# A change to a kernel

A Trainium2 kernel in Tile. Each change is traced through the code before it is run; then its result is given, and at the end why.

## The kernel

This version passes the check below. Parts that the changes do not touch are left out, as marked.

~~~python
from contextlib import ExitStack
import concourse.bass as bass
import concourse.tile as tile
from concourse import mybir
from concourse.bass import ds
from concourse.masks import make_identity
from concourse._compat import with_exitstack
F32 = mybir.dt.float32
BF16 = mybir.dt.bfloat16
I32 = mybir.dt.int32
AF = mybir.ActivationFunctionType
ALU = mybir.AluOpType
AX = mybir.AxisListType
PSUM = bass.MemoryType.PSUM
DRAM = bass.MemoryType.DRAM
P = 128
# ... lines 17 to 19 left out
SB = 4
NC = 4
# ... lines 22 to 25 left out
def blocks_and_slots(n, lam):
    import math
    tail, p, below = [], math.exp(-lam), 0.0
    for d in range(int(20 * lam) + 60):
        tail.append(max(1.0 - below, 0.0))
        below += p
        p *= lam / (d + 1)
    low = bins_of_degrees(lam)
    def most(mean):
        return mean + 4.0 * math.sqrt(mean) + 1.0
    many = next(d for d in range(low + 1, len(tail)) if most(n * tail[d]) <= P)
    assert many - low < BINS
    deepest = max(d for d in range(len(tail)) if n * tail[d] >= 5e-4)
    of_class = [n / NC * ((1.0 if d <= low else tail[d]) - tail[many]) for d in range(many)]
    own = int((of_class[0] - 4.0 * math.sqrt(of_class[0])) // P)
    def beyond(mean, dev, room):
        u = (mean - room) / dev
        at, up = math.exp(-u * u / 2) / math.sqrt(2 * math.pi), (1 + math.erf(u / 2 ** 0.5)) / 2
        m = dev * (u * up + at)
        return m, math.sqrt(max(dev * dev * ((u * u + 1) * up + u * at) - m * m, 0.0))
    left = []
    for mean in of_class:
        m, dev = beyond(mean, math.sqrt(mean), own * P)
        some = 1.0 if m > 1e-3 else 0.0
        one = NC * m + 4.0 * math.sqrt(NC) * dev + some
        m, dev = beyond(own * P, math.sqrt(mean), mean)
        share = mean * NC / n
        two = (mean * NC + 4.0 * math.sqrt(n * share * max(1 - share, 0.0) + 1.0) - NC * own * P
               + NC * m + 4.0 * math.sqrt(NC) * dev + 1.0)
        left.append(min(one, two) if some else one)
    rest = -(-int(n - NC * own * P - n * tail[many] + 4.0 * math.sqrt(n * tail[many]) + 1.0) // P)
    def slots(counts, b):
# ... lines 58 to 63 stand in the diff
    tc: tile.TileContext,
    x: bass.AP,
    src: bass.AP,
    dst: bass.AP,
    etype: bass.AP,
    ntype: bass.AP,
    Wk: bass.AP,
    Wq: bass.AP,
    Wv: bass.AP,
    Wa: bass.AP,
    Watt: bass.AP,
    Wmsg: bass.AP,
    pri: bass.AP,
    skip: bass.AP,
    ln_g: bass.AP,
    ln_b: bass.AP,
    ff_w: bass.AP,
    ff_b: bass.AP,
    out: bass.AP,
):
    nc = tc.nc
    N, D = out.shape
    NP = x.shape[0]
    NT = NP // P
    EC = src.shape[1]
    NCH = EC // J
    L, TY, _, _ = Wk.shape
    _, H, RT, HS, _ = Watt.shape
    HP = H // 2
    TG = RT // 16
    TC = TY // NC
    LOW = bins_of_degrees(P * EC / N)
    MANY, CB, own_slots, top_slots, rest_slots = blocks_and_slots(N, P * EC / N)
    KB = own_slots * NC + top_slots + rest_slots
    NB = len(KB)
    TOP0 = NC * CB * P
    REST0 = TOP0 + P
    RB = len(rest_slots)
    NR = NB * P
# ... lines 103 to 110 stand in the diff
    tabs = [dram.tile([NP * RT, 2 * D], F32, name=f"tab{l}") for l in range(L)]
    kvs = dram.tile([PAD, 1], I32, name="kvs")
    typed = dram.tile([NB, P], BF16, name="typed")
    xrd = dram.tile([NR, D], F32, name="xrd")
    hrd = dram.tile([NR, D], F32, name="hrd")
    qrd = [dram.tile([NR, D], F32, name=f"qrd{l}") for l in range(L)]
    ident = keep.tile([P, P], F32, name="ident")
    make_identity(nc, ident)
    ell = keep.tile([P, KS], I32, name="ell")
    neg = keep.tile([P, KS], F32, name="neg")
    degr = keep.tile([P, NB], F32, name="degr")
    nonempty = keep.tile([P, NB], F32, name="nonempty")
    start = keep.tile([P, NB], I32, name="start")
    node = keep.tile([P, NB], I32, name="node")
    row2 = keep.tile([P, TG, NB], I32, name="row2")
    alpha = keep.tile([P, L, NB], F32, name="alpha")
    beta = keep.tile([P, L, NB], F32, name="beta")
    over = keep.tile([1, 1], I32, name="over")
    deepest = keep.tile([1, 1], I32, name="deepest")
    wkqv = wts.tile([P, 3, TY, D], F32, name="wkqv")
    wq0 = wts.tile([P, TY, D], F32, name="wq0")
    wa = wts.tile([P, TY, D], F32, name="wa")
# ... lines 133 to 140 left out
    def load_typed(to, w):
        nc.scalar.dma_start(to, w.rearrange("t d o -> d t o"))
    def load_edge_weights(l):
        nc.vector.memset(bdk, 0.0)
        nc.vector.memset(bdv, 0.0)
        for h in range(H):
            s = slice(h * HS, (h + 1) * HS)
# ... lines 148 to 171 left out
    def superblocks(n):
        k = -(-n // SB)
        for c in range(k):
            yield n * c // k, n * (c + 1) // k - n * c // k
    def rows(ap, i0, k):
        return ap[i0 * P:(i0 + k) * P, :].rearrange("(i p) d -> p i d", p=P)
    def masked(pool, types, ntb, hT, n):
        for t in types:
            xm = pool.tile([P, SB * P], F32, name="xm", bufs=TC)
            nc.vector.scalar_tensor_tensor(xm[:, :n], ntb[:, :n], float(t), hT[:, :n],
                                           op0=ALU.is_equal, op1=ALU.mult)
            yield t, xm
    def typed_linear(pool, types, ntb, hT, n, outs):
        types = list(types)
        for t, xm in masked(pool, types, ntb, hT, n):
            for ps, w in outs:
                nc.tensor.matmul(ps[:, :n], w[:, t, :], xm[:, :n],
                                 start=(t == types[0]), stop=(t == types[-1]))
    def transposed(nps, src_of, k):
        tr = nps.tile([P, SB * P], F32, name="nb")
        for i in range(k):
            nc.tensor.transpose(tr[:, i * P:(i + 1) * P], src_of(i), ident)
        return tr
    def table_block(pool, ps_pool, kT, vT, i, share, bufs, store, w=1):
        for tg in range(TG):
            tt = slice(tg * 16, (tg + 1) * 16)
            st = pool.tile([P, 16, 2 * D], F32, name="st", bufs=bufs)
            for half, (yT, bd) in enumerate(((kT, bdk), (vT, bdv))):
                for hp in range(0, HP, w):
                    pt = ps_pool.tile([P, w, SB * P], F32, name="tb").rearrange(
                        "p b (t c) -> p b t c", t=16)
                    for b in range(w):
                        s = slice((hp + b) * 2 * HS, (hp + b + 1) * 2 * HS)
                        nc.tensor.matmul(pt[:, b], yT[s, i * P:(i + 1) * P], bd[s, tt, :],
                                         start=True, stop=True)
                    c0 = half * D + hp * 2 * HS
                    to = st[:, :, c0:c0 + w * 2 * HS].rearrange("p t (b c) -> p b t c", b=w)
                    if hp in share:
                        nc.vector.tensor_copy(to, pt)
                    else:
                        nc.scalar.copy(to, pt)
                yield
            store(tg, st)
    prep = ctx.enter_context(ExitStack())
    pp = prep.enter_context(tc.tile_pool(name="prep", bufs=1))
    pp2 = prep.enter_context(tc.tile_pool(name="prep2", bufs=2))
    pps = prep.enter_context(tc.tile_pool(name="prep_ps", bufs=1, space=PSUM))
    dsti = pp.tile([P, EC], I32, name="dsti")
    srci = pp.tile([P, EC], I32, name="srci")
    eti = pp.tile([P, EC], I32, name="eti")
# ... lines 222 to 232 stand in the diff
    rowi = pp.tile([P, 1], I32, name="rowi")
    nc.gpsimd.iota(rowi, pattern=[[0, 1]], base=0, channel_multiplier=1)
    nodef = pp.tile([P, NT], F32, name="nodef")
    nc.gpsimd.iota(nodef, pattern=[[P, NT]], base=0, channel_multiplier=1,
                   allow_small_or_imprecise_dtypes=True)
    colf = pp.tile([P, P], F32, name="colf")
    nc.vector.tensor_copy(colf, coli)
    rowf = pp.tile([P, 1], F32, name="rowf")
    nc.vector.tensor_copy(rowf, rowi)
    ones = pp.tile([P, P], F32, name="ones")
    nc.vector.memset(ones, 1.0)
    colb = pp.tile([P, P], BF16, name="colb")
    nc.vector.tensor_copy(colb, colf)
    below = pp.tile([P, P], F32, name="below")
# ... lines 247 to 252 stand in the diff
    nc.vector.tensor_tensor(falls[:, EC - 1:], dsti[:, EC - 1:], nxt, op=ALU.is_gt)
    nfalls = pp.tile([P, 1], F32, name="nfalls")
    nc.vector.tensor_reduce(nfalls, falls, axis=AX.X, op=ALU.add)
    nf_ps = pps.tile([1, 1], F32, name="ps")
    nc.tensor.matmul(nf_ps, nfalls, ones[:, 0:1], start=True, stop=True)
    nfi = pp.tile([1, 1], I32, name="nfi")
# ... lines 259 to 265 stand in the diff
        nc.vector.tensor_single_scalar(hii, dsti, 7, op=ALU.arith_shift_right)
        nc.vector.tensor_copy(lob, loi)
        nc.vector.tensor_copy(hib, hii)
        deg_ps = pps.tile([P, NT], F32, name="ps")
        for c in range(NCH):
            cols = slice(c * J, (c + 1) * J)
            ol = pp2.tile([P, J, P], BF16, name="ol")
            oh = pp2.tile([P, J, NT], BF16, name="oh")
            nc.vector.tensor_tensor(ol, lob[:, cols].unsqueeze(2).to_broadcast([P, J, P]),
                                    colb.unsqueeze(1).to_broadcast([P, J, P]), op=ALU.is_equal)
            yield "degrees"
            nc.vector.tensor_tensor(oh, hib[:, cols].unsqueeze(2).to_broadcast([P, J, NT]),
                                    colb[:, :NT].unsqueeze(1).to_broadcast([P, J, NT]),
                                    op=ALU.is_equal)
            for j in range(J):
                nc.tensor.matmul(deg_ps, ol[:, j, :], oh[:, j, :],
                                 start=(c == 0 and j == 0), stop=(c == NCH - 1 and j == J - 1))
            yield "degrees"
        yield
        deg = pp.tile([P, NT], F32, name="deg")
        nc.vector.tensor_copy(deg, deg_ps)
        tot_ps = pps.tile([P, NT], F32, name="ps")
        nc.tensor.matmul(tot_ps, ones, deg, start=True, stop=True)
        tot = pp.tile([P, NT], F32, name="tot")
        yield
        nc.vector.tensor_copy(tot, tot_ps)
        pre_ps = pps.tile([P, NT], F32, name="ps")
        nc.tensor.matmul(pre_ps, above, deg, start=True, stop=True)
        ptr = pp.tile([P, NT], F32, name="ptr")
        yield
        nc.vector.tensor_tensor_scan(ptr, ones[:, :NT], tot, 0.0, op0=ALU.mult, op1=ALU.add)
        nc.vector.tensor_tensor(ptr, ptr, tot, op=ALU.subtract)
        nc.vector.tensor_tensor(ptr, ptr, pre_ps, op=ALU.add)
        got.append((deg, ptr))
        yield
    unsorted = nc.values_load(nfi[0:1, 0:1], min_val=0, max_val=P * EC)
    cnt = dram.tile([NP + P, 1], I32, name="cnt")
    order = dram.tile([P * EC, 2], I32, name="order")
    with tc.If(unsorted > 0):
        found = []
        for _ in degrees(found):
# ... lines 307 to 311 left out
        with tc.For_i(0, EC, 1) as j:
# ... lines 313 to 317 left out
            c0 = pp.tile([P, 1], I32, name="c0")
            nc.gpsimd.indirect_dma_start(
                out=c0, out_offset=None, in_=cnt[:],
                in_offset=bass.IndirectOffsetOnAxis(ap=pair[:, 0:1], axis=0))
            dr_ps = pps.tile([P, P], F32, name="ps")
            nc.tensor.transpose(dr_ps, df.to_broadcast([P, P]), ident)
            same = pp.tile([P, P], F32, name="same")
            nc.vector.tensor_scalar(same, dr_ps, df, None, op0=ALU.is_equal)
# ... lines 326 to 328 left out
            nc.vector.tensor_reduce(n_same, same, axis=AX.X, op=ALU.add)
            n_prior = pp.tile([P, 1], F32, name="n_prior")
            nc.vector.tensor_reduce(n_prior, prior, axis=AX.X, op=ALU.add)
            c0f = pp.tile([P, 1], F32, name="c0f")
            nc.vector.tensor_copy(c0f, c0)
            pos = pp.tile([P, 1], I32, name="pos")
            nc.vector.tensor_tensor(pos, n_prior, c0f, op=ALU.add)
            c1 = pp.tile([P, 1], I32, name="c1")
            nc.vector.tensor_tensor(c1, n_same, c0f, op=ALU.add)
            last = pp.tile([P, 1], F32, name="last")
            nc.vector.tensor_scalar(last, n_prior, 1.0, n_same, op0=ALU.add, op1=ALU.is_equal)
            spare = pp.tile([P, 1], F32, name="spare")
            nc.vector.tensor_scalar(spare, rowf, float(NP), None, op0=ALU.add)
            nc.vector.tensor_tensor(df, df, spare, op=ALU.subtract)
            nc.vector.tensor_tensor(df, df, last, op=ALU.mult)
            to = pp.tile([P, 1], I32, name="to")
            nc.vector.tensor_tensor(to, df, spare, op=ALU.add)
            nc.gpsimd.indirect_dma_start(
                out=cnt[:], out_offset=bass.IndirectOffsetOnAxis(ap=to[:, 0:1], axis=0),
                in_=c1, in_offset=None)
            nc.gpsimd.indirect_dma_start(
                out=order[:], out_offset=bass.IndirectOffsetOnAxis(ap=pos[:, 0:1], axis=0),
                in_=pair, in_offset=None)
        both = pp.tile([P, EC, 2], I32, name="both")
        nc.sync.dma_start(both, order.rearrange("(p j) c -> p j c", p=P))
        nc.vector.tensor_copy(dsti, both[:, :, 0])
        nc.vector.tensor_copy(kvi, both[:, :, 1])
    nc.sync.dma_start(kvs[:P * EC, 0].rearrange("(p j) -> p j", p=P), kvi)
    zrow = pp.tile([P, 1], I32, name="zrow")
    nc.vector.memset(zrow, 0)
    nc.sync.dma_start(kvs[P * EC:, :], zrow)
    zeros = pp.tile([P, 2 * D], F32, name="zeros")
    nc.vector.memset(zeros, 0.0)
# ... lines 362 to 371 stand in the diff
            deg, ptr = found[0]
            real = pp.tile([P, NT], F32, name="real")
            nc.vector.tensor_scalar(real, nodef, float(N), None, op0=ALU.is_lt)
            nc.vector.tensor_tensor(deg, deg, real, op=ALU.mult)
            clsi = pp.tile([P, NT], I32, name="clsi")
            nc.vector.tensor_single_scalar(clsi, nti, TC.bit_length() - 1,
                                           op=ALU.arith_shift_right)
            key = pp.tile([P, NT], F32, name="key")
            nc.vector.tensor_scalar(key, deg, float(LOW), 0.0, op0=ALU.subtract, op1=ALU.max)
            nc.vector.tensor_scalar(key, key, float(BINS - 1), float(BINS - 1),
                                    op0=ALU.min, op1=ALU.subtract)
            nc.vector.scalar_tensor_tensor(key, clsi, float(BINS), key,
                                           op0=ALU.mult, op1=ALU.subtract)
            none = pp.tile([P, NT], F32, name="none")
            nc.vector.tensor_scalar(none, real, -1.0, -float(NR + P), op0=ALU.add, op1=ALU.mult)
            nc.vector.tensor_tensor(key, key, none, op=ALU.add)
            def keys_of(i0, k):
                oc = pp2.tile([P, SB, P], F32, name="oc")
                nc.vector.tensor_tensor(
                    oc[:, :k], key[:, i0:i0 + k].unsqueeze(2).to_broadcast([P, k, P]),
                    colf.unsqueeze(1).to_broadcast([P, k, P]), op=ALU.is_equal)
                return oc
            hist_ps = pps.tile([P, NT], F32, name="ps")
            for i0, k in superblocks(NT):
                oc = keys_of(i0, k)
                for i in range(k):
                    nc.tensor.matmul(hist_ps[:, i0 + i:i0 + i + 1], oc[:, i, :], ones[:, 0:1],
# ... lines 399 to 401 left out
            hist = pp.tile([P, NT], F32, name="hist")
            nc.vector.tensor_copy(hist, hist_ps)
            tot = pp.tile([P, 1], F32, name="ctot")
            nc.vector.tensor_reduce(tot, hist, axis=AX.X, op=ALU.add)
            same = pp.tile([P, P], F32, name="sameclass")
            sh = BINS.bit_length() - 1
            cc = pp.tile([P, 2, P], I32, name="cc")
# ... lines 409 to 433 left out
            suf_ps = pps.tile([P, 1], F32, name="ps")
# ... lines 435 to 445 left out
            pre_ps = pps.tile([P, 2], F32, name="ps")
# ... lines 447 to 450 left out
            sum_ps = pps.tile([P, 2], F32, name="ps")
# ... lines 452 to 460 left out
            shift_ps = pps.tile([P, P], F32, name="ps")
# ... lines 462 to 480 left out
            for i0, k in superblocks(NT):
                oc = keys_of(i0, k)
                c_ps = pps.tile([P, SB, P], F32, name="ps")
# ... lines 484 to 489 left out
                to = pp2.tile([P, SB, P], F32, name="rl", bufs=1)
# ... lines 491 to 516 left out
            say_ps = pps.tile([P, 4, NB], F32, name="ps")
            for i0, k in superblocks(NT):
                sl = slice(i0, i0 + k)
# ... lines 520 to 542 left out
            nc.vector.tensor_scalar(gap, meta[:, 0], 0.0, float(NP + 1),
                                    op0=ALU.is_equal, op1=ALU.mult)
            nc.vector.tensor_tensor(meta[:, 0], meta[:, 0], gap, op=ALU.add)
            nc.vector.tensor_scalar(node, meta[:, 0], -1.0, None, op0=ALU.add)
            for tg in range(TG):
                nc.vector.tensor_scalar(row2[:, tg], meta[:, 0], float(TG), float(tg - TG),
                                        op0=ALU.mult, op1=ALU.add)
            some = pp.tile([P, NB], I32, name="some")
            nc.vector.tensor_scalar(some, meta[:, 0], -1.0, float(NP - 1),
                                    op0=ALU.add, op1=ALU.min)
            ty_ps = pps.tile([NB, P], F32, name="ps")
            nc.tensor.transpose(ty_ps, meta[:, 3], ident)
            yield
            tyr = pp.tile([NB, P], BF16, name="tyr")
            nc.vector.tensor_copy(tyr, ty_ps)
            nc.sync.dma_start(typed, tyr)
            yield "gathers"
            for i0, k in superblocks(NB):
                for b in range(i0, i0 + k):
                    nc.gpsimd.indirect_dma_start(
                        out=ell[:, KO[b]:KO[b] + KB[b]], out_offset=None, in_=kvs[:],
                        in_offset=bass.IndirectOffsetOnAxis(ap=start[:, b:b + 1], axis=0))
                    nc.vector.tensor_scalar(neg[:, KO[b]:KO[b] + KB[b]], colf[:, :KB[b]],
                                            degr[:, b:b + 1], -BIG, op0=ALU.is_ge, op1=ALU.mult)
                yield "gathers"
                xr = tp.tile([P, SB, D], F32, name="xr")
                for i in range(k):
                    nc.gpsimd.indirect_dma_start(
                        out=xr[:, i, :], out_offset=None, in_=x,
                        in_offset=bass.IndirectOffsetOnAxis(ap=some[:, i0 + i:i0 + i + 1], axis=0))
                nc.gpsimd.dma_start(rows(xrd, i0, k), xr[:, :k])
                yield "gathers"
            yield "done"
            onehot = pp.tile([P, NB, TY], F32, name="onehot", tag="both")
            nc.vector.tensor_tensor(onehot, meta[:, 3].unsqueeze(2).to_broadcast([P, NB, TY]),
                                    colf[:, :TY].unsqueeze(1).to_broadcast([P, NB, TY]),
                                    op=ALU.is_equal)
            for l in range(L):
# ... lines 581 to 587 stand in the diff
                nc.vector.tensor_scalar(beta[:, l], alpha[:, l], -1.0, 1.0,
                                        op0=ALU.mult, op1=ALU.add)
                nc.vector.tensor_scalar(alpha[:, l], alpha[:, l], 0.5, None, op0=ALU.mult)
                yield
            room = pp.tile([P, NB], F32, name="room")
            for b in range(NB):
                nc.vector.memset(room[:, b:b + 1], float(KB[b]))
                if b % 4 == 3:
                    yield
            two = pp.tile([P, 2], F32, name="two")
            nc.vector.tensor_tensor(room, degr, room, op=ALU.is_gt)
            nc.vector.tensor_reduce(two[:, 0:1], room, axis=AX.X, op=ALU.max)
            nc.vector.tensor_tensor(two[:, 0:1], two[:, 0:1], full, op=ALU.max)
            nc.vector.tensor_reduce(two[:, 1:2], degr, axis=AX.X, op=ALU.max)
            two_ps = pps.tile([2, P], F32, name="ps")
            nc.tensor.transpose(two_ps, two, ident)
            yield
            most = pp.tile([2, 1], F32, name="most")
            nc.vector.tensor_reduce(most, two_ps, axis=AX.X, op=ALU.max)
# ... lines 607 to 664 stand in the diff
    def arm(fast):
        puts = []
        outs_put, results = [], []
        STB = 3 if fast else 2
        ep = ctx2.enter_context(tc.tile_pool(name="ep", bufs=2))
        npl = ctx2.enter_context(tc.tile_pool(name="npl", bufs=1))
        eps = npl.tile([P, 1], F32, name="eps")
        nc.vector.memset(eps, LN_EPS)
        nps = ctx2.enter_context(tc.tile_pool(name="nps", bufs=2 if fast else 5, space=PSUM))
        tps = ctx2.enter_context(tc.tile_pool(name="tps", bufs=3, space=PSUM))
        sbs = []
        if fast:
            mixed = [(NC * CB + i0, k, range(TY)) for i0, k in superblocks(1 + RB)]
            for c in range(NC):
                for i0, k in reversed(list(superblocks(CB))):
                    sbs.append((c * CB + CB - i0 - k, k, range(c * TC, (c + 1) * TC)))
                sbs += mixed[c * len(mixed) // (NC - 1):(c + 1) * len(mixed) // (NC - 1)]
        else:
            sbs = [(i0, k, range(TY)) for i0, k in superblocks(NB)]
        def types_of(i0, k):
            ntb = npl.tile([P, SB * P], BF16, name="ntb", bufs=4)
            nc.sync.dma_start(
                ntb[:, :k * P],
                typed.rearrange("b p -> (b p)")[i0 * P:(i0 + k) * P].unsqueeze(0)
                .to_broadcast([P, k * P]))
            return ntb
        def old_rows(of, i0, k, tag):
            hr = npl.tile([P, SB, D], F32, name="hr", tag=tag)
            nc.sync.dma_start(hr[:, :k], rows(of, i0, k))
            return hr
        def q_rows(ps, k, tag):
            qT = npl.tile([P, SB * P], F32, name="qT", tag="th")
            nc.scalar.copy(qT[:, :k * P], ps[:, :k * P])
            yield
            tq = transposed(nps, lambda i: qT[:, i * P:(i + 1) * P], k)
            q = ep.tile([P, SB, D], F32, name="q", tag=tag, bufs=2 if tag == "q" else 1)
            nc.scalar.copy(q[:, :k].rearrange("p i d -> p (i d)"), tq[:, :k * P])
            return q
        def queries0(got, i0, k, types):
            ntb, hr = types_of(i0, k), old_rows(xrd, i0, k, "hq")
            hT = transposed(nps, lambda i: hr[:, i, :], k)
            yield
            ps = nps.tile([P, SB * P], F32, name="nb")
# ... lines 708 to 716 left out
        def edges(l):
            queries = queries1 if l else queries0
            got, work, pieces = [], [], []
# ... lines 720 to 747 left out
                pair = tps.tile([P, 2, SB * P], F32, name="tb")
                nc.scalar.copy(pair[:, 1, :D], got[s][0][:, i, :])
                return pair[:, 1, :D], pair
            def finished(s, i, chunks, kvt, a, pair, sums, den):
                i0, k, _ = sbs[s]
# ... lines 753 to 767 left out
                nc.vector.tensor_reduce(den[:, i, :], w.rearrange("p k h -> p h k"),
                                        axis=AX.X, op=ALU.add)
# ... lines 770 to 787 left out
                nc.vector.tensor_reduce(sums[:, i, :], acc.rearrange("p k c -> p c k"),
                                        axis=AX.X, op=ALU.add)
# ... lines 790 to 805 left out
            for s, (i0, k, types) in enumerate(sbs):
# ... lines 807 to 812 left out
                for i in range(k):
# ... lines 814 to 827 left out
                    for j0, j1 in chunks:
# ... lines 829 to 831 left out
                        for j in range(j0, j1):
                            at = KO[b] + j
                            get = nc.gpsimd.indirect_dma_start(
                                out=kv[:, j - j0, :], out_offset=None, in_=tabs[l][:],
                                in_offset=bass.IndirectOffsetOnAxis(ap=ell[:, at:at + 1], axis=0))
                            if l == 1:
                                for put in puts:
                                    tc.add_manual_dep(
# ... lines 840 to 842 left out
                                        reason="rows of the table")
# ... lines 844 to 849 left out
                        nc.vector.tensor_reduce(a[:, j0:j1, :],
                                                kk.rearrange("p k (h d) -> p k h d", h=H),
                                                axis=AX.X, op=ALU.add)
# ... lines 853 to 913 left out
        def nodes(l, i0, k, types, sums, den, ntb, table):
# ... lines 915 to 917 left out
            hr = old_rows(hrd if last else xrd, i0, k, "hr")
            hag = yield from normalized(sums, den, i0, k)
            hT = transposed(nps, lambda i: hag[:, i, :], k)
            yield
            y = nps.tile([P, SB * P], F32, name="nb")
# ... lines 923 to 951 left out
            hT = transposed(nps, lambda i: hs[:, i, :], k)
# ... lines 953 to 957 left out
            if not last:
                if fast and i0 == sbs[0][0]:
                    scale_edge_weights()
                if fast and len(types) > TC:
# ... lines 962 to 965 left out
                    outs = []
                    for js in ((0, 1), (2,)):
                        outs += [nps.tile([P, SB * P], F32, name="nb") for _ in js]
# ... lines 969 to 974 left out
                        for j in js:
                            if j < 2:
                                to = npl.tile([P, SB * P], F32, name=f"kvT{j}", bufs=2)
                                nc.scalar.copy(to[:, :n], outs[j][:, :n])
                                outs[j] = to
                elif fast:
# ... lines 981 to 983 left out
                    outs = []
                    for j in range(3):
                        ps = nps.tile([P, SB * P], F32, name="nb")
# ... lines 987 to 991 left out
                        if j < 2:
                            to = npl.tile([P, SB * P], F32, name=f"kvT{j}", bufs=2)
                            nc.scalar.copy(to[:, :n], ps[:, :n])
                            outs[j] = to
                else:
                    outs = [nps.tile([P, SB * P], F32, name="nb") for _ in range(3)]
                    typed_linear(npl, types, ntb, hT, n, [(outs[j], wkqv[:, j]) for j in range(3)])
                    for j in range(2):
                        to = npl.tile([P, SB * P], F32, name=f"kvT{j}", bufs=2)
# ... lines 1001 to 1009 left out
            f = nps.tile([P, SB * P], F32, name="nb")
# ... lines 1011 to 1027 left out
        def pieces_of(i0, k, kT, vT, share):
            late = []
            def scatter(tg, st, b):
                put = nc.gpsimd.indirect_dma_start(
                    out=tabs[1].rearrange("(n t) c -> n (t c)", t=16),
                    out_offset=bass.IndirectOffsetOnAxis(ap=row2[:, tg, b:b + 1], axis=0),
                    in_=st.rearrange("p t c -> p (t c)"), in_offset=None,
                    bounds_check=NP * TG - 1, oob_is_err=False)
# ... lines 1036 to 1047 left out
            for i in range(k):
                def store(tg, st, b=i0 + i):
                    late.append([3, (tg, st, b)])
# ... lines 1051 to 1054 left out
        def put_out(o, i0, i):
            b = i0 + i
            put = nc.gpsimd.indirect_dma_start(
# ... lines 1058 to 1063 left out
        def edges_any(l):
            with tc.tile_pool(name="sp", bufs=1) as sp:
                if l == 0:
                    for i0, k, types in sbs:
                        got = []
# ... lines 1069 to 1084 left out
                with tc.For_i(0, rounds, 1):
                    for b in range(NB):
                        ki = sp.tile([P, 1], I32, name="ki", bufs=2)
                        nc.gpsimd.indirect_dma_start(
                            out=ki, out_offset=None, in_=kvs[:],
                            in_offset=bass.IndirectOffsetOnAxis(ap=pos[:, b:b + 1], axis=0))
                        kv = sp.tile([P, 2 * D], F32, name="skv", bufs=2)
                        nc.gpsimd.indirect_dma_start(
                            out=kv, out_offset=None, in_=tabs[l][:],
                            in_offset=bass.IndirectOffsetOnAxis(ap=ki[:, 0:1], axis=0))
                        off = sp.tile([P, 1], F32, name="off", bufs=2)
# ... lines 1096 to 1098 left out
                        e = sp.tile([P, 2, H], F32, name="se", bufs=2)
                        a = sp.tile([P, H], F32, name="sa", bufs=2)
                        nc.vector.tensor_reduce(a, kv[:, :D].rearrange("p (h d) -> p h d", h=H),
                                                axis=AX.X, op=ALU.add)
                        nc.vector.tensor_scalar(a, a, off, None, op0=ALU.add)
                        mn = sp.tile([P, H], F32, name="smn", bufs=2)
                        nc.vector.tensor_tensor(mn, m[:, b, :], a, op=ALU.max)
                        nc.vector.tensor_tensor(e[:, 0], m[:, b, :], mn, op=ALU.subtract)
                        nc.vector.tensor_tensor(e[:, 1], a, mn, op=ALU.subtract)
                        nc.scalar.activation(e, e, AF.Exp)
                        nc.vector.tensor_copy(m[:, b, :], mn)
                        nc.vector.tensor_tensor(den[:, b, :], den[:, b, :], e[:, 0], op=ALU.mult)
                        nc.vector.tensor_tensor(den[:, b, :], den[:, b, :], e[:, 1], op=ALU.add)
                        for what, w in ((acc[:, b, :], e[:, 0]), (kv[:, D:], e[:, 1])):
                            v = what.rearrange("p (h d) -> p h d", h=H)
                            nc.vector.tensor_tensor(
                                v, v, w.unsqueeze(2).to_broadcast([P, H, HS]), op=ALU.mult)
                        nc.vector.tensor_tensor(acc[:, b, :], acc[:, b, :], kv[:, D:], op=ALU.add)
                    nc.vector.tensor_scalar(left, left, -1.0, None, op0=ALU.add)
                    nc.vector.tensor_scalar(pos, pos, 1.0, float(PAD - 1),
                                            op0=ALU.add, op1=ALU.min)
                nc.vector.tensor_scalar(den, den, 1e-30, None, op0=ALU.max)
                for i0, k, types in sbs:
                    made = []
                    for _ in nodes(l, i0, k, types, acc[:, i0:i0 + k], den[:, i0:i0 + k],
                                   types_of(i0, k), made.append):
                        pass
# ... lines 1126 to 1131 stand in the diff
                    load_typed(wkqv[:, i], w[1])
                load_edge_weights(1)
                if not fast:
                    scale_edge_weights()
            else:
                load_typed(wa, Wa[1])
            if fast:
                edges(l)
            else:
                edges_any(l)
    full = nc.values_load(over[0:1, 0:1], min_val=0, max_val=1)
    with tc.If(full < 1) as cmp:
        with ExitStack() as ctx2:
            ctx2.enter_context(tc.manual_schedule(engines={mybir.EngineType.Pool}))
            arm(True)
    with cmp.Else():
# ... lines 1148 to 1150 left out
def _padded(a, shape, fill):
    import numpy as _np
# ... lines 1153 to 1156 left out
def kernel(**inputs):
    import numpy as _np
    import concourse.bacc as _bacc
    from concourse.bass_utils import run_bass_kernel_spmd as _run
# ... lines 1161 to 1175 left out
    for name, a in given.items():
        arrays[f"in_{name}_dram"] = a
        args.append(nc.dram_tensor(f"in_{name}_dram", a.shape, mybir.dt.from_np(a.dtype),
                                   kind="ExternalInput").ap())
    args.append(nc.dram_tensor("out_0_dram", (n, d), F32, kind="ExternalOutput").ap())
# ... lines 1181 to 1184 left out
~~~

## The check

Each version is built for the chip and then run in the instruction-level simulator with its race detector on. The run must end, and the outputs must be finite and agree with the reference within bounds. A version can fail by a data race, a semaphore race, a deadlock, NaN or inf, wrong values, a read of memory that it has not written, or a refusal by the build. The simulator fills memory that was never written with NaN and refuses most reads of bytes that still belong to an earlier tile. Tile gives a tile its slot at its first write; tiles of one tag take their slots in the order in which the code first writes them, while other ready work may be reordered; a deadlock over slots is found when the kernel is built.

## Change 1, to the kernel above

~~~diff
--- before.py
+++ after.py
@@ -58,6 +58,16 @@
         return max([1] + [d for d in range(1, many) if counts[d] > b * P + 0.5])
     return (many, own, [slots([most(m) for m in of_class], b) for b in range(own)], [deepest],
             [slots(left, b) for b in range(rest)])
+def windows_of_types(n, pad, types, width):
+    import math
+    low, high = [0], [0]
+    for t in range(1, types):
+        share = t / types
+        mean, dev = pad + n * share, math.sqrt(n * share * (1 - share))
+        low.append(max(0, int((mean - 5.0 * dev) // P) * P))
+        high.append(int(mean + 5.0 * dev) + 1)
+    assert n / types + pad + 5.0 * math.sqrt(n / types) <= width
+    return low, high
 @with_exitstack
 def kernel_body(
     ctx: ExitStack,
@@ -103,8 +113,13 @@
     KO = [sum(KB[:b]) for b in range(NB)]
     KS = sum(KB)
     PAD = P * EC + P
+    STB0 = 3
     assert D == P and H * HS == D and H == 8 and HS == 16 and EC % J == 0 and NP > N and L == 2
     assert max(KB) * H + P <= 512 and max(KB) <= P and min(KB) >= CH and NR >= NP and NB <= P and TY == NC * TC
+    WIN = SB * P
+    LO, HI = windows_of_types(N, NP - N, TY, WIN)
+    WC = max(HI[t] - LO[t] for t in range(TY)) + WIN
+    WB = -(-WC // P)
     keep = ctx.enter_context(tc.tile_pool(name="keep", bufs=1))
     wts = ctx.enter_context(tc.tile_pool(name="wts", bufs=1))
     dram = ctx.enter_context(tc.tile_pool(name="dram", bufs=1, space=DRAM))
@@ -222,11 +237,12 @@
     kvi = pp.tile([P, EC], I32, name="kvi")
     nxt = pp.tile([P, 1], I32, name="nxt")
     nti = pp.tile([P, NT], I32, name="nti")
+    ntr = pp.tile([NT, P], I32, name="ntr")
+    nc.sync.dma_start(ntr, ntype.rearrange("(i p) -> i p", p=P))
     nc.sync.dma_start(dsti, dst[0:P])
     nc.sync.dma_start(nxt, dst[1:P + 1, 0:1])
     nc.sync.dma_start(srci, src)
     nc.sync.dma_start(eti, etype)
-    nc.sync.dma_start(nti, ntype.rearrange("(i p) -> p i", p=P))
     load_first()
     coli = pp.tile([P, P], I32, name="coli")
     nc.gpsimd.iota(coli, pattern=[[1, P]], base=0, channel_multiplier=0)
@@ -247,6 +263,92 @@
     nc.vector.tensor_scalar(below, colf, rowf, None, op0=ALU.is_lt)
     above = pp.tile([P, P], F32, name="above")
     nc.vector.tensor_scalar(above, colf, rowf, None, op0=ALU.is_gt)
+    tp = prep.enter_context(tc.tile_pool(name="tp", bufs=2))
+    tlin = prep.enter_context(tc.tile_pool(name="tlin", bufs=1, space=PSUM))
+    tnb = prep.enter_context(tc.tile_pool(name="tnb", bufs=5, space=PSUM))
+    above_b = pp.tile([P, P], BF16, name="above_b")
+    nc.vector.tensor_copy(above_b, above)
+    ones_b = pp.tile([P, P], BF16, name="ones_b")
+    nc.vector.memset(ones_b, 1.0)
+    base_t = pp.tile([P, 2, TY], F32, name="base_t")
+    for t in range(TY):
+        nc.gpsimd.memset(base_t[:, 0, t:t + 1], float(LO[t]))
+        nc.gpsimd.memset(base_t[:, 1, t:t + 1], float(HI[t] - LO[t]))
+    wide = TY * NT
+    half = wide // 2
+    ntrf = pp.tile([NT, P], F32, name="ntrf")
+    nc.vector.tensor_copy(ntrf, ntr)
+    nt_ps = pps.tile([P, NT], F32, name="ps")
+    nc.tensor.transpose(nt_ps, ntrf, ident[:NT, :NT])
+    ntf = pp.tile([P, NT], F32, name="ntf")
+    nc.vector.tensor_copy(ntf, nt_ps)
+    nc.vector.tensor_copy(nti, ntf)
+    ty1 = tp.tile([P, TY, NT], BF16, name="ty1", tag="st", bufs=STB0)
+    nc.vector.tensor_tensor(ty1, ntf.unsqueeze(1).to_broadcast([P, TY, NT]),
+                            colf[:, :TY].unsqueeze(2).to_broadcast([P, TY, NT]), op=ALU.is_equal)
+    ty1f = ty1.rearrange("p t i -> p (t i)")
+    sums_t = tp.tile([P, 4, wide], F32, name="sums_t", tag="st", bufs=STB0)
+    cnt_t, run_t, at_t, got_t = (sums_t[:, i] for i in range(4))
+    for h in range(2):
+        c_ps = tnb.tile([P, SB * P], F32, name="tb")
+        nc.tensor.matmul(c_ps[:, :half], ones_b, ty1f[:, h * half:(h + 1) * half],
+                         start=True, stop=True)
+        nc.vector.tensor_copy(cnt_t[:, h * half:(h + 1) * half], c_ps[:, :half])
+    nc.vector.tensor_tensor_scan(run_t, ones[:, 0:1].to_broadcast([P, wide]), cnt_t, 0.0,
+                                 op0=ALU.mult, op1=ALU.add)
+    nc.vector.tensor_tensor(run_t, run_t, cnt_t, op=ALU.subtract)
+    for h in range(2):
+        b_ps = tnb.tile([P, SB * P], F32, name="tb")
+        nc.tensor.matmul(b_ps[:, :half], above_b, ty1f[:, h * half:(h + 1) * half],
+                         start=True, stop=True)
+        nc.vector.tensor_tensor(at_t[:, h * half:(h + 1) * half],
+                                run_t[:, h * half:(h + 1) * half], b_ps[:, :half], op=ALU.add)
+    nc.vector.tensor_tensor(got_t, at_t, ty1f, op=ALU.mult)
+    place = pp.tile([P, NT], F32, name="place")
+    nc.vector.tensor_reduce(place, got_t.rearrange("p (t i) -> p i t", t=TY), axis=AX.X, op=ALU.add)
+    placei = pp.tile([P, NT], I32, name="placei")
+    nc.vector.tensor_copy(placei, place)
+    placep = pp.tile([P, 2, NT], I32, name="placep")
+    nc.vector.tensor_single_scalar(placep[:, 0], placei, P - 1, op=ALU.bitwise_and)
+    nc.vector.tensor_single_scalar(placep[:, 1], placei, 7, op=ALU.arith_shift_right)
+    placeb = pp.tile([P, 2, NT], BF16, name="placeb")
+    nc.vector.tensor_copy(placeb, placep)
+    row1 = tp.tile([P, NT, P], BF16, name="row1", tag="st", bufs=STB0)
+    col1 = tp.tile([P, NT, 2, NT], BF16, name="col1", tag="st", bufs=STB0)
+    inv_ps = pps.tile([P, 2, NT], F32, name="ps")
+    for i0 in range(0, NT, 17):
+        sl = slice(i0, min(i0 + 17, NT))
+        k = sl.stop - sl.start
+        nc.vector.tensor_tensor(col1[:, sl, 1], placeb[:, 1, sl].unsqueeze(2).to_broadcast([P, k, NT]),
+                                colb[:, :NT].unsqueeze(1).to_broadcast([P, k, NT]), op=ALU.is_equal)
+        nc.vector.tensor_tensor(col1[:, sl, 0], col1[:, sl, 1],
+                                colb[:, sl].unsqueeze(2).to_broadcast([P, k, NT]), op=ALU.mult)
+        nc.vector.tensor_scalar(col1[:, sl, 1], col1[:, sl, 1], rowf, None, op0=ALU.mult)
+        nc.vector.tensor_tensor(row1[:, sl], placeb[:, 0, sl].unsqueeze(2).to_broadcast([P, k, P]),
+                                colb.unsqueeze(1).to_broadcast([P, k, P]), op=ALU.is_equal)
+        for i in range(sl.start, sl.stop):
+            nc.tensor.matmul(inv_ps, row1[:, i], col1[:, i], start=(i == 0), stop=(i == NT - 1))
+    inv2 = pp.tile([P, 2, NT], F32, name="inv2")
+    nc.vector.tensor_copy(inv2, inv_ps)
+    inv = pp.tile([P, NT], I32, name="inv")
+    nc.vector.scalar_tensor_tensor(inv, inv2[:, 0], float(P), inv2[:, 1], op0=ALU.mult, op1=ALU.add)
+    rows1 = pp.tile([P, TG, NT], I32, name="rows1")
+    for tg in range(TG):
+        nc.vector.tensor_scalar(rows1[:, tg], inv, float(TG), float(tg), op0=ALU.mult, op1=ALU.add)
+    first_t = pp.tile([P, 2, TY], F32, name="first_t")
+    nc.vector.tensor_copy(first_t[:, 0], run_t.rearrange("p (t i) -> p t i", t=TY)[:, :, 0])
+    nc.vector.tensor_tensor(first_t[:, 0], first_t[:, 0], base_t[:, 0], op=ALU.subtract)
+    nc.vector.tensor_scalar(first_t[:, 1], first_t[:, 0], 0.0, None, op0=ALU.max)
+    nc.vector.tensor_tensor(first_t[:, 1], first_t[:, 1], base_t[:, 1], op=ALU.min)
+    shift_t = pp.tile([P, TY], I32, name="shift_t")
+    nc.vector.tensor_copy(shift_t, first_t[:, 1])
+    odd_t = pp.tile([P, 2, TY], F32, name="odd_t")
+    nc.vector.tensor_tensor(odd_t[:, 0], first_t[:, 0], first_t[:, 1], op=ALU.not_equal)
+    nc.vector.tensor_reduce(odd_t[:, 1], cnt_t.rearrange("p (t i) -> p t i", t=TY),
+                            axis=AX.X, op=ALU.add)
+    nc.vector.tensor_scalar(odd_t[:, 1], odd_t[:, 1], float(WIN), None, op0=ALU.is_gt)
+    odd = pp.tile([P, 1], F32, name="odd")
+    nc.vector.tensor_reduce(odd, odd_t.rearrange("p a t -> p (a t)"), axis=AX.X, op=ALU.max)
     nc.vector.scalar_tensor_tensor(kvi, srci, float(RT), eti, op0=ALU.mult, op1=ALU.add)
     falls = pp.tile([P, EC], F32, name="falls", tag="lo")
     nc.vector.tensor_tensor(falls[:, :EC - 1], dsti[:, :EC - 1], dsti[:, 1:], op=ALU.is_gt)
@@ -259,7 +361,7 @@
     nc.vector.tensor_copy(nfi, nf_ps)
     def degrees(got):
         loi = pp.tile([P, EC], I32, name="loi", tag="lo")
-        hii = pp.tile([P, EC], I32, name="hii")
+        hii = pp.tile([P, EC], I32, name="hii", tag="srci")
         lob = pp.tile([P, EC], BF16, name="lob")
         hib = pp.tile([P, EC], BF16, name="hib")
         nc.vector.tensor_single_scalar(loi, dsti, P - 1, op=ALU.bitwise_and)
@@ -362,10 +464,7 @@
     for r in range(N * RT, NP * RT, P):
         n = min(P, NP * RT - r)
         nc.sync.dma_start(tabs[1][r:r + n, :], zeros[:n])
-    with tc.tile_pool(name="tp", bufs=2) as tp, \
-            tc.tile_pool(name="tlin", bufs=1, space=PSUM) as tlin, \
-            tc.tile_pool(name="tnb", bufs=5, space=PSUM) as tnb, \
-            tc.manual_schedule(engines={mybir.EngineType.Pool}):
+    with tc.manual_schedule(engines={mybir.EngineType.Pool}):
         def rank_order():
             found = []
             yield from degrees(found)
@@ -581,7 +680,7 @@
                 sk = pp2.tile([P, TY], F32, name="sk")
                 nc.scalar.dma_start(sk, skip[l:l + 1, :].to_broadcast([P, TY]))
                 nc.scalar.activation(sk, sk, AF.Sigmoid)
-                oa = pp.tile([P, NB, TY], F32, name="oa", tag="hii")
+                oa = pp.tile([P, NB, TY], F32, name="oa", tag="srci")
                 nc.vector.tensor_tensor(oa, onehot, sk.unsqueeze(1).to_broadcast([P, NB, TY]),
                                         op=ALU.mult)
                 nc.vector.tensor_reduce(alpha[:, l], oa, axis=AX.X, op=ALU.add)
@@ -607,58 +706,95 @@
             mt_ps = pps.tile([1, 2], F32, name="ps")
             nc.tensor.transpose(mt_ps, most, ident[0:2, 0:2])
             yield
-            nc.vector.tensor_copy(over, mt_ps[:, 0:1])
+            nc.vector.tensor_tensor(over, mt_ps[:, 0:1], odd[0:1, :], op=ALU.max)
             nc.vector.tensor_scalar(deepest, mt_ps[:, 1:2], 1.0, None, op0=ALU.max)
             yield
         ranking = rank_order()
-        def linears0(got, i0, k):
-            n = k * P
-            hr = tp.tile([P, SB, D], F32, name="hr")
-            nc.gpsimd.dma_start(hr[:, :k], rows(x, i0, k))
-            ntb = tp.tile([P, SB * P], I32, name="ntb")
-            nc.gpsimd.dma_start(
-                ntb[:, :n], ntype[i0 * P:i0 * P + n].unsqueeze(0).to_broadcast([P, n]))
-            yield
-            tr = tlin.tile([P, SB * P], F32, name="l0")
-            for i in range(k):
-                nc.tensor.transpose(tr[:, i * P:(i + 1) * P], hr[:, i, :], ident)
-            hT = tp.tile([P, SB * P], F32, name="hT")
-            nc.scalar.copy(hT[:, :n], tr[:, :n])
-            ps = [tlin.tile([P, SB * P], F32, name=f"l{i}") for i in range(2)]
-            yield
-            for t, xm in masked(tp, range(TY), ntb, hT, n):
-                for i in range(2):
-                    nc.tensor.matmul(ps[i][:, :n], wkqv[:, i, t, :], xm[:, :n],
-                                     start=(t == 0), stop=(t == TY - 1))
+        engines = (mybir.EngineType.PE, mybir.EngineType.Activation, mybir.EngineType.DVE)
+        def spans(t):
+            end = min(-(-(HI[t] + WIN) // P), NT)
+            return LO[t] // P, end, (LO[t + 1] if t + 1 < TY else NT * P) // P
+        held = {}
+        def linears0(got, t):
+            b0, b1, _ = spans(t)
+            old = spans(t - 1)[1] if t else b0
+            n = b1 - old
+            if n:
+                xg = tp.tile([P, WB, D], F32, name="xg", bufs=1)
+                for i in range(n):
+                    nc.gpsimd.indirect_dma_start(
+                        out=xg[:, i, :], out_offset=None, in_=x,
+                        in_offset=bass.IndirectOffsetOnAxis(ap=inv[:, old + i:old + i + 1], axis=0))
+            at = nc.values_load(shift_t[0:1, t:t + 1], engines=engines, min_val=0,
+                                max_val=HI[t] - LO[t],
+                                skip_runtime_bounds_check_because="held between 0 and the most")
+            yield
+            hT, kT, vT = (tp.tile([P, w], F32, name=name)
+                          for name, w in (("hT", WB * P), ("kT", WC), ("vT", WC)))
+            if t + 1 < TY and HI[t + 1] - LO[t] > WIN:
+                for yT in (kT, vT):
+                    nc.gpsimd.memset(yT[:, WIN:HI[t + 1] - LO[t]], 0.0)
+            if t:
+                was = spans(t - 1)[0] * P
+                for to, of, end in ((hT, held[0], old * P), (kT, held[1], HI[t]),
+                                    (vT, held[2], HI[t])):
+                    nc.vector.tensor_copy(to[:, :end - LO[t]], of[:, LO[t] - was:end - was])
+            yield
+            for i0 in range(0, n, SB):
+                k = min(SB, n - i0)
+                tr = tlin.tile([P, SB * P], F32, name="l0")
+                for i in range(k):
+                    nc.tensor.transpose(tr[:, i * P:(i + 1) * P], xg[:, i0 + i, :], ident)
+                c0 = (old - b0 + i0) * P
+                nc.scalar.copy(hT[:, c0:c0 + k * P], tr[:, :k * P])
                 yield
-            kT, vT = (tp.tile([P, SB * P], F32, name=f"yT{i}") for i in range(2))
-            nc.scalar.copy(kT[:, :n], ps[0][:, :n])
-            nc.scalar.copy(vT[:, :n], ps[1][:, :n])
+            if b1 == NT and (b1 - b0) * P < HI[t] - LO[t] + WIN:
+                nc.vector.memset(hT[:, (b1 - b0) * P:], 0.0)
+            for i, yT in enumerate((kT, vT)):
+                ps = tlin.tile([P, SB * P], F32, name=f"l{i}")
+                nc.tensor.matmul(ps, wkqv[:, i, t, :], hT[:, ds(at, WIN)], start=True, stop=True)
+                yield
+                if i:
+                    nc.vector.tensor_copy(yT[:, ds(at, WIN)], ps)
+                else:
+                    nc.scalar.copy(yT[:, ds(at, WIN)], ps)
+                yield
+            held.clear()
+            held.update(enumerate((hT, kT, vT)))
             got.append((kT, vT))
-            yield
         load_later()
-        got, stage = [], ""
-        sbs = list(superblocks(NT))
-        for _ in linears0(got, *sbs[0]):
+        tables0 = []
+        def put0(st, tg, b):
+            put = nc.gpsimd.indirect_dma_start(
+                out=tabs[0].rearrange("(n t) c -> n (t c)", t=16),
+                out_offset=bass.IndirectOffsetOnAxis(ap=rows1[:, tg, b:b + 1], axis=0),
+                in_=st.rearrange("p t c -> p (t c)"), in_offset=None,
+                bounds_check=NP * TG - 1, oob_is_err=False)
+            for other in tables0:
+                tc.declare_no_dep(put.ins, other.ins, reason="rows of other nodes")
+            tables0.append(put)
+        got, stage, late = [], "", []
+        for _ in linears0(got, 0):
             pass
-        for s, (i0, k) in enumerate(sbs):
-            beside = linears0(got, *sbs[s + 1]) if s + 1 < len(sbs) else iter(())
-            for i in range(k):
-                def store(tg, st, b=i0 + i):
-                    nc.sync.dma_start(
-                        tabs[0].rearrange("(n g t) c -> g n (t c)", g=TG, t=16)[
-                            tg, b * P:(b + 1) * P, :],
-                        st.rearrange("p t c -> p (t c)"))
-                for half, _ in enumerate(table_block(tp, tnb, *got[s], i, (1,), 3, store)):
+        for t in range(TY):
+            b0, _, b1 = spans(t)
+            beside = linears0(got, t + 1) if t + 1 < TY else iter(())
+            for b in range(b0, b1):
+                def store(tg, st, b=b):
+                    late.append((st, tg, b))
+                share = () if stage in ("", "degrees") else (1,)
+                for half, _ in enumerate(table_block(tp, tnb, *got[t], b - b0, share, STB0, store)):
                     next(beside, None)
-                    if half % 4 == 3:
-                        next(beside, None)
+                    if half % 2 and len(late) > 1:
+                        put0(*late.pop(0))
                     if stage != "gathers" or half % 2:
                         stage = next(ranking, None)
-                    if stage not in ("degrees", "gathers"):
+                    if stage != "gathers":
                         stage = next(ranking, None)
             for _ in beside:
                 pass
+        while late:
+            put0(*late.pop(0))
         for _ in ranking:
             pass
     prep.close()
@@ -1126,6 +1262,28 @@
                     for gen in made:
                         for _ in gen:
                             pass
+        if not fast:
+            for i0, k in superblocks(NT):
+                n = k * P
+                hr = old_rows(x, i0, k, "hr")
+                nti4 = npl.tile([P, SB * P], I32, name="nti4")
+                nc.sync.dma_start(
+                    nti4[:, :n], ntype[i0 * P:i0 * P + n].unsqueeze(0).to_broadcast([P, n]))
+                hT = transposed(nps, lambda i: hr[:, i, :], k)
+                outs = [nps.tile([P, SB * P], F32, name="nb") for _ in range(2)]
+                typed_linear(npl, range(TY), nti4, hT, n, [(outs[j], wkqv[:, j]) for j in range(2)])
+                for j in range(2):
+                    to = npl.tile([P, SB * P], F32, name=f"kvT{j}", bufs=2)
+                    nc.scalar.copy(to[:, :n], outs[j][:, :n])
+                    outs[j] = to
+                for i in range(k):
+                    def store(tg, st, b=i0 + i):
+                        nc.sync.dma_start(
+                            tabs[0].rearrange("(n g t) c -> g n (t c)", g=TG, t=16)[
+                                tg, b * P:(b + 1) * P, :],
+                            st.rearrange("p t c -> p (t c)"))
+                    for _ in table_block(ep, tps, outs[0], outs[1], i, (), STB, store):
+                        pass
         for l in range(L):
             if l == 0:
                 for i, w in enumerate((Wk, Wv, Wq)):
~~~

### Trace

1. The hunks, in order.
- Adds `windows_of_types`, giving `LO`, `HI` per type.
- Adds `STB0 = 3`, `WIN = 512`, `WC`, `WB`.
- Loads `ntr` [NT, P]; drops the DMA into `nti`.
- Opens `tp`, `tlin`, `tnb` early under `prep`; computes a sort by type (`place`, `inv`, `rows1`, `shift_t`, `odd`) with four tiles of tag "st", `inv_ps` of tag "ps" and `c_ps`, `b_ps` of tag "tb".
- `hii` and `oa` move to tag "srci".
- The `with` keeps only `manual_schedule`.
- `over` takes the max with `odd`.
- `linears0` is rewritten with windows at a register offset `at`; `tabs[0]` is written by scatters (`put0`).
- The slow arm rebuilds `tabs[0]`.

2. Sizes. The shapes are in lines left out. `colb[:, :NT]` needs NT ≤ 128, and `c_ps[:, :half]` needs TY·NT/2 ≤ 512. The step of 17 and the assert `n / types + pad + 5·sqrt(n/types) <= 512` fit an assumed example: NT = 51, TY = 16, N near 6500, pad 28. Then wide = 816, half = 408, and `inv_ps` has 102 fp32 columns, inside one bank. PSUM banks: `pps` 1, `tlin` 2 (l0, l1), `tnb` 5, total 8. The same 8 were open together before, since `pps` lived through the old `with`.

3. Tag "st", three slots: is there a deadlock? First writes come in this order: `ty1` (slot 1), `sums_t` (2), `col1` (3), `row1` (fourth). `row1` needs `ty1` released. The last reader of `ty1` is `tensor_tensor(got_t, at_t, ty1f)`, before the loop, so the slot is free. `sums_t` is last read in `odd_t[:, 1]`, which depends on no later "st" tile. No cycle forms here.

4. Tag "srci", one slot. `srci` is read by `kvi = srci·RT + eti`, and `hii` is first written afterwards in `degrees`. `hii` is last read by `tensor_copy(hib, hii)`, well before `oa`. The chain is the old "hii" chain with one more tile in front. The loads of `srci` are unchanged.

5. Sort values. `above[p, c] = c > p`, so as lhsT it counts earlier partitions of the same column. Counts of 0/1 accumulate in fp32. `placeb` holds integers ≤ 127, exact in bf16. Each place has exactly one node, so `inv_ps` holds the block index and the partition, and `inv = 128·i + p`. `start=(i == 0)` covers the whole output once. `nti` is now written by `tensor_copy(nti, ntf)` before `clsi` reads it. Padded nodes count as type 0 in `mean = pad + n·share`; the fill value is in lines left out.

6. Window numbers for the example. t = 1: mean 434, dev 19.5, LO 256, HI 532. t = 2: mean 840, dev 26.7, LO 640, HI 974. t = 8: mean 3278, dev 40.3, LO 3072, HI 3480. t = 15: mean 6122, dev 19.5, LO 6016, HI 6220.

7. Is `hT` written wherever the matmul reads? t = 0: `spans` gives b0 = 0, b1 = 4, and `hT[:, 0:512]` comes from four transposes, read at `at = 0`. t = 1: b0 = 2, b1 = ceil(1044/128) = 9, old = 4, n = 5. The copy fills `[0:256]` from `held[0][256:512]`, and the transposes fill 256..896. The read ends at most at 276 + 512 = 788. t = 15: b0 = 47, b1 = min(53, 51), and 4·128 = 512 < 204 + 512, so `memset(hT[:, (b1 - b0) * P:], 0.0)` fills the tail. Covered on all three trips.

8. Is `kT` written wherever it is read? Its readers are `table_block`, up to LO[t+1], and the next copy, up to HI[t+1]. t = 0: the window writes 0..512, the memset writes `[512:532]`, and the next copy reads 256..532. t = 1: the copy writes local 0..276, the window writes `at..at+512` with at ≤ 276, and the memset writes `[512:718]`. The window covers 276..512 for any `at`, so 0..718 is complete. The last type has no memset and needs 0..512, which the copy and the window give. Since true first ≤ HI[t], each type's window overwrites the earlier type's values from its own first node on, so the values are right whenever `odd` is 0.

9. Can the memset land after the window write and zero valid columns? Both write the same tile, the memset is traced first, and Tile tracks write-after-write per tile. This rests on the builder giving `yT[:, ds(at, WIN)]` a range that covers `min_val..max_val`; the Trainium skill does not say how. The clamp `max 0`, `min base_t[:, 1]` keeps `at + 512 ≤ WC`. The register-offset writes go to SBUF in fp32, so the narrow-write rule of the Trainium skill's "PSUM — Partial Sum Buffer" does not apply. GpSimd touches only SBUF.

10. Slots of `kT`, `vT`, `hT`, two each. `kT(t+1)` is first written while `table_block` reads `kT(t)`. It takes the slot of `kT(t-1)`, whose readers are all traced earlier, because `for _ in beside` drains each round. `xg` (one slot) is refilled after the previous transposes. In `tlin`, "l0" alternates `tr` and `ps`, each copied out before the next tile.

11. Delayed scatters against three "st" slots, with Pool in traced order. `table_block` yields twice per tg, once per half, and `store` runs on the resume after the second. After A is stored, `late = [A]` while B is written, and `len(late) > 1` is false. After B is stored, C takes the third slot at an even `half`; at the next odd one `put0(A)` is traced. D's first write comes on the next resume and finds A's scatter already traced. At most three are live. Across blocks `half` restarts at 0 with the same pattern. Pool work between (gathers, memsets) waits only on earlier traced instructions.

12. Do undeclared scatters overlap in DRAM? `declare_no_dep` removes order between puts. Rows are `inv·TG + tg`; `inv` is a permutation, and the blocks `range(b0, b1)` tile 0..NT once, with indices unique inside each DMA as the Trainium skill's "DMA: Bandwidth & Descriptors" demands. The readers of `tabs[0]` sit inside the later `tc.If`, scheduled as a unit after earlier work. Whether each put keeps its edge to those gathers is builder behaviour; layer 1 uses a manual edge only within one block.

13. SBUF. `hT` grows to about 8·512 B, `kT` and `vT` to about 3.7 KiB, each doubled; `xm` (TC·2 KiB) and `ntb` leave `tp`, and `hii` loses its slot. "st" stays 16 KiB, above `col1` (10.4 KiB), `row1` and `sums_t` (13 KiB each). The total needs EC and cannot be formed. The slow arm adds `nti4`, 2 KiB, to `npl`. It holds `hT` and two `outs` among five "nb" banks. Which layer `wkqv` holds there is in lines left out; that arm runs only when `over` is 1.

14. Weighing. No printed line gives a certain fault. Remaining risks, in order: a space refusal at build, then an ordering gap around the register-offset windows, then the unordered scatters. The riskiest new access is the copy `of[:, LO[t] - was:end - was]` up to HI[t], closed by `nc.gpsimd.memset(yT[:, WIN:HI[t + 1] - LO[t]], 0.0)`. The forecast is a pass.

Verdict before the run: it passes the check (chance of passing: 62 in 100).

### Result

The version passed the check. It also gave the right result on a Trainium2 chip.

## Why change 1 passed

A near version read memory that it had not written, or went out of bounds:

~~~text
RuntimeError: Attempt to read data for sbuf tensor kT_1843 (id: 221) accessed memory that's partially uninitialized
~~~

From that version to this one:

~~~diff
--- before.py
+++ after.py
@@ -732,4 +732,7 @@
             hT, kT, vT = (tp.tile([P, w], F32, name=name)
                           for name, w in (("hT", WB * P), ("kT", WC), ("vT", WC)))
+            if t + 1 < TY and HI[t + 1] - LO[t] > WIN:
+                for yT in (kT, vT):
+                    nc.gpsimd.memset(yT[:, WIN:HI[t + 1] - LO[t]], 0.0)
             if t:
                 was = spans(t - 1)[0] * P
~~~

The weak point is the carry-over `nc.vector.tensor_copy(to[:, :end - LO[t]], of[:, LO[t] - was:end - was])`. For `kT` and `vT` it has `end = HI[t]`, a bound fixed at build time, so type t's tile is read up to column HI[t+1] − LO[t].

That tile's other writers are its own carry-over, 0..HI[t] − LO[t], and the window `yT[:, ds(at, WIN)]`, whose end depends on the data. With a small `at`, the columns from `at + WIN` to HI[t+1] − LO[t] have no writer.

`nc.gpsimd.memset(yT[:, WIN:HI[t + 1] - LO[t]], 0.0)` closes this gap. Since 0 ≤ `at` ≤ HI[t] − LO[t], the copy and the window always cover 0..WIN, and the memset covers the rest. It is traced before the window write, so valid columns replace the zeros.

The near version lacks these lines, and its message names `kT_1843` as "partially uninitialized". The reader is not named; it is likely this copy, because the reads of `table_block` end at LO[t+1], inside the window when `odd` is 0. The deciding rule comes from the message: a read of unwritten bytes such as this copy's is refused by the simulator even if they are overwritten later. With `odd` 0 the next window would replace them, so harm on a chip is unlikely (not run).

The trace in hindsight. The forecast was right. Step 8 decided it, and step 14 named the closing memset.

Step 2 is false in saying that the assert, like the step of 17 (51 = 3·17, which does), would "fit an assumed example": for N = 6500, pad 28, 16 types, 406.25 + 28 + 100.8 = 535, above 512, so the assert would fail. Steps 6, 7, 8 and 13 use that guess; the window numbers recount correctly for it, and the coverage argument holds for any `LO`, `HI` from `windows_of_types` as long as the last type's blocks end within 512 columns of its `LO`. Step 13 has two sizes wrong even for that guess: t = 7 gives LO 2560 and HI 3072, so `WC` is 512 + 512 = 1024 and `kT` and `vT` take 4 KiB each, not 3.7, and `col1` takes 51·2·51·2 = 10404 bytes, which is 10.2 KiB, not 10.4; neither changes its conclusion.

Steps 5 and 13 noted left-out lines; steps 9 and 12 rested on builder behaviour. The result settles space and shows no race on register-offset windows or scatters in this run. It does not show whether the slow arm ran.

To carry over. When a tile is written through a register-offset window and later read over a range fixed at build time, take the offset at both ends of its clamp and check that some write covers every column read, including columns whose values are overwritten afterwards.
